# A change to a kernel

A Trainium2 kernel in Tile. Each change is traced through the code before it is run; then its result is given, and at the end why.

## The kernel

This version passes the check below.

~~~python
from contextlib import ExitStack
import concourse.bass as bass
import concourse.tile as tile
from concourse import bass_isa, mybir
from concourse._compat import with_exitstack
from concourse.masks import make_identity
F32 = mybir.dt.float32
BF16 = mybir.dt.bfloat16
F32R = mybir.dt.float32r
F8 = mybir.dt.float8e4
I8 = mybir.dt.int8
I32 = mybir.dt.int32
AF = mybir.ActivationFunctionType
ALU = mybir.AluOpType
AX = mybir.AxisListType
PSUM = bass.MemoryType.PSUM
P = 128
THRESHOLD = 0.05
QMAX = 7.0
EPS = 1e-8
class InOrder:
    def __init__(self, tc, engine):
        self._tc, self._engine = tc, engine
    def __getattr__(self, name):
        make = getattr(self._engine, name)
        return lambda *args, **kw: self._tc.keep_in_program_order(make(*args, **kw))
@with_exitstack
def tile_cond_ternary_ffn(
    ctx: ExitStack,
    tc: tile.TileContext,
    x: bass.AP,
    conditions: bass.AP,
    weights: bass.AP,
    W1: bass.AP,
    b1: bass.AP,
    W2: bass.AP,
    b2: bass.AP,
    out: bass.AP,
):
    nc = tc.nc
    pe, act, dve, pool, sp = (
        InOrder(tc, e) for e in (nc.tensor, nc.scalar, nc.vector, nc.gpsimd, nc.sync)
    )
    B, C, T = x.shape
    S, _, D = weights.shape
    H = W1.shape[0]
    assert 2 * C == P and 2 * D == P and W1.shape[1] == T and C == D
    NT = T // P
    NH = H // P
    PAIRS = 4
    BLK = PAIRS * P
    NB = B // (2 * PAIRS)
    NG = 4
    GH = NH // NG
    WCH = GH * T
    LAG = 2
    const = ctx.enter_context(tc.tile_pool(name="const", bufs=1))
    big = ctx.enter_context(tc.tile_pool(name="big", bufs=22))
    gather = ctx.enter_context(tc.tile_pool(name="gather", bufs=PAIRS))
    half = ctx.enter_context(tc.tile_pool(name="half", bufs=6))
    ps_c = ctx.enter_context(tc.tile_pool(name="ps_c", bufs=2, space=PSUM))
    ps_h = ctx.enter_context(tc.tile_pool(name="ps_h", bufs=2, space=PSUM))
    ps_y = ctx.enter_context(tc.tile_pool(name="ps_y", bufs=1, space=PSUM))
    x_blk = x.rearrange("(n j p) c t -> n (p c) j t", j=PAIRS, p=2)
    out_blk = out.rearrange("(n j p) c t -> n (p c) j t", j=PAIRS, p=2)
    def pair_of_pairs(h):
        return slice(h * PAIRS // 2, (h + 1) * PAIRS // 2)
    def load_x(n):
        xt = big.tile([P, PAIRS, T], F32, tag="big", name=f"xt_{n}")
        for h in range(2):
            js = pair_of_pairs(h)
            sp.dma_start(out=xt[:, js, :], in_=x_blk[n][:, js, :])
        return xt
    first = big.tile([P, 5, max(B, P)], F32, tag="big", name="first")
    cond_i = first[:, 0, :B].bitcast(I32)
    sp.dma_start(out=cond_i, in_=conditions.partition_broadcast(P))
    nat1, nat2 = [], []
    for g in range(NG):
        w = big.tile([P, GH, T], F32, tag="big", name=f"nat1_{g}")
        rows1 = W1[g * GH * P : (g + 1) * GH * P, :].rearrange("(k p) t -> p k t", p=P)
        for ks in [slice(0, GH)] if g < NG - 1 else [slice(0, GH // 2), slice(GH // 2, GH)]:
            sp.dma_start(out=w[:, ks, :], in_=rows1[:, ks, :])
        nat1.append(w)
    x_next = load_x(0)
    b1n = first[:NH, 4, :P]
    sp.dma_start(out=b1n, in_=b1.rearrange("(k p) -> k p", p=P))
    for g in range(NG):
        w = big.tile([P, NT, GH * P], F32, tag="big", name=f"nat2_{g}")
        sp.dma_start(
            out=w,
            in_=W2[:, g * GH * P : (g + 1) * GH * P].rearrange("(i p) h -> p i h", p=P),
        )
        nat2.append(w)
    b2b = const.tile([P, T], F32)
    sp.dma_start(out=b2b, in_=b2.partition_broadcast(P))
    ident_b = const.tile([P, P], BF16)
    make_identity(nc, ident_b)
    ident_f = const.tile([P, P], F32)
    make_identity(nc, ident_f)
    ones_b = const.tile([P, P], BF16)
    pool.memset(ones_b, 1.0)
    ones_f = const.tile([P, P], F32)
    pool.memset(ones_f, 1.0)
    chan = const.tile([P, 1], I32)
    for h in range(2):
        pool.iota(chan[h * C : (h + 1) * C, :], pattern=[[0, 1]], base=0, channel_multiplier=1)
    chan_f = const.tile([P, 1], F32)
    dve.tensor_copy(chan_f, chan)
    rows = const.tile([P, B // 2], I32)
    cond_f = first[:, 1, :B]
    dve.tensor_copy(cond_f, cond_i)
    wrap = first[:, 2, :B]
    dve.tensor_scalar(wrap, cond_f, 0.0, float(S), ALU.is_lt, ALU.mult)
    dve.tensor_tensor(cond_f, cond_f, wrap, ALU.add)
    dve.tensor_scalar(cond_f, cond_f, 0.0, float(S - 1), ALU.max, ALU.min)
    cond_2 = cond_f.rearrange("p (j two) -> p j two", two=2)
    def half_of(h):
        return slice(h * C, (h + 1) * C)
    for h in range(2):
        dve.tensor_scalar(
            rows[half_of(h), :],
            cond_2[half_of(h), :, h],
            float(C),
            chan_f[half_of(h), :],
            ALU.mult,
            ALU.add,
        )
    table = weights.rearrange("s c d -> (s c) d")
    diag = const.tile([P, PAIRS, P], F32)
    pool.memset(diag, 0.0)
    def fetch(n, j):
        pair = n * PAIRS + j
        wg = gather.tile([P, D], F32, tag="wg", name=f"wg_{pair}")
        pool.indirect_dma_start(
            out=wg[:, :],
            out_offset=None,
            in_=table,
            in_offset=bass.IndirectOffsetOnAxis(ap=rows[:, pair : pair + 1], axis=0),
        )
        return wg
    def place(j, wg):
        for h in range(2):
            pool.tensor_copy(diag[half_of(h), j, h * D : (h + 1) * D], wg[half_of(h), :])
    def parts(n):
        return [big.tile([P, NT, BLK], F32R, tag="big", name=f"x{k}_{n}") for k in range(2)]
    def split(src, hi, lo, engine=dve):
        act.copy(hi, src)
        engine.tensor_tensor(lo, src, hi, ALU.subtract)
    def mix(xt, j, pc):
        for c in range(NT):
            pe.matmul(
                out=pc[:, c, :],
                lhsT=xt[:, j, c * P : (c + 1) * P],
                rhs=diag[:, j, :],
                start=True,
                stop=True,
            )
    def condition(n, j, xt, two):
        pc = ps_c.tile([P, NT, P], F32, tag="pc", name=f"pc_{n}_{j}")
        mix(xt, j, pc)
        split(pc, *(t[:, :, j * P : (j + 1) * P] for t in two))
    w1t = big.tile([P, NH, NT, P], F8, tag="big", name="w1t")
    w1t_f = w1t.rearrange("p h c k -> p h (c k)")
    w2t = big.tile([P, NH, T], F8, tag="big", name="w2t")
    def spread(top1, out, wide_top):
        dve.tensor_copy(wide_top, top1.to_broadcast([P, P]))
        tops = ps_c.tile([P, P], F32, tag="pc", name=f"tops_{out.name}")
        pe.transpose(tops, wide_top, ident_f)
        return tops
    def thresholds(w, top, room):
        top1 = const.tile([P, 1], F32, name=f"top1_{w}")
        dve.tensor_reduce(top1, top, AX.X, ALU.max)
        delta = const.tile([P, 1], F32, name=f"delta_{w}")
        tops = spread(top1, delta, room)
        yield
        dve.tensor_reduce(delta, tops, AX.X, ALU.max)
        dve.tensor_scalar(delta, delta, THRESHOLD, None, ALU.mult)
        minus = const.tile([P, 1], F32, name=f"minus_{w}")
        dve.tensor_scalar(minus, delta, -1.0, None, ALU.mult)
        yield delta, minus
    def alpha_of(w, sums, count):
        dve.tensor_scalar(count, count, 1.0, None, ALU.max)
        dve.reciprocal(count, count)
        alpha = const.tile([P, 1], F32, name=f"alpha_{w}")
        dve.tensor_tensor(alpha, sums, count, ALU.mult)
        return alpha
    def turn(dst, src, name):
        pt = ps_c.tile([P, len(src), NT, P], BF16, tag="pc", name=f"pt_{name}")
        for i, tiles in enumerate(src):
            for c, t in enumerate(tiles):
                pe.transpose(pt[:, i, c, :], t, ident_b)
        return lambda engine, dst=dst, i=slice(0, len(src)): (
            engine.copy(dst, pt[:, i], saturate=False)
            if engine is act
            else engine.tensor_copy(dst, pt[:, i], saturate=False)
        )
    def turn1(g, i, sign):
        hc = g * GH + 2 * i
        return turn(
            w1t[:, hc : hc + 2],
            [
                [sign[:, (2 * i + k) * T + c * P :][:, :P] for c in range(NT)]
                for k in range(2)
            ],
            f"1_{g}_{i}",
        )
    def turn2(g, i, sign):
        hc = g * GH + 2 * i
        return turn(
            w2t[:, hc : hc + 2].rearrange("p k (c d) -> p k c d", c=NT),
            [
                [sign[:, c * GH * P + (2 * i + k) * P :][:, :P] for c in range(NT)]
                for k in range(2)
            ],
            f"2_{g}_{i}",
        )
    def flat(w):
        return w.rearrange("p a b -> p (a b)")
    signs = [big.tile([P, 2, WCH], BF16, tag="big", name=f"signs_{i}") for i in range(2)]
    junk = big.tile([P, 2, WCH], BF16, tag="big", name="junk")
    above, above_last = junk[:, 0, :], junk[:, 1, :]
    top_1 = const.tile([P, NG + 1], F32)
    sums1 = const.tile([P, NG], F32)
    def sign1(g):
        act.activation(signs[g // 2][:, g % 2, :], flat(nat1[g]), AF.Sign)
    def abs1(g):
        if g == NG - 1:
            mags.append(big.tile([P, GH, T], F32, tag="big", name="mag"))
        else:
            mags.append(nat1[g])
        act.activation(flat(mags[g]), flat(nat1[g]), AF.Abs)
    mags = []
    idle = ps_h.tile([P, T], F32, tag="ph", name="idle")
    pool.memset(above[:, :T], 1.0)
    for _ in range(64):
        pe.matmul(out=idle, lhsT=ones_b, rhs=above[:, :T], start=True, stop=True)
    def largest1(i, w):
        dve.tensor_reduce(
            top_1[:, i : i + 1], flat(w), AX.X, ALU.max, apply_absolute_value=True
        )
    for g in range(NG - 1):
        largest1(g, nat1[g])
        sign1(g)
        abs1(g)
    for h in range(2):
        largest1(NG - 1 + h, nat1[NG - 1][:, h * GH // 2 : (h + 1) * GH // 2, :])
    fetched = [fetch(0, j) for j in range(PAIRS)]
    for j in range(PAIRS):
        place(j, fetched[j])
    fetched = [fetch(1, j) for j in range(PAIRS)]
    two_next = parts(0)
    pcs = []
    def mix0(j):
        pc = ps_y.tile([P, NT, P], F32, tag=f"py{j}", name=f"pc_0_{j}")
        mix(x_next, j, pc)
        pcs.append(pc)
    def hi0(j):
        act.copy(two_next[0][:, :, j * P : (j + 1) * P], pcs[j])
    def lo0(j):
        part = slice(j * P, (j + 1) * P)
        dve.tensor_tensor(
            two_next[1][:, :, part], pcs[j], two_next[0][:, :, part], ALU.subtract
        )
    find = thresholds("w1", top_1, first[:, 3, :P])
    next(find)
    delta1, minus1 = next(find)
    mix0(0)
    mix0(1)
    hi0(0)
    hi0(1)
    tern1 = {}
    def mask1(g):
        both = big.tile([P, 2, WCH], BF16, tag="big", name=f"tern1_{g}")
        dve.tensor_scalar(both[:, 0, :], flat(mags[g]), delta1, None, ALU.is_gt)
        tern1[g] = both
    def signed1(g):
        both = tern1[g]
        dve.tensor_tensor(
            both[:, 1, :], both[:, 0, :], signs[g // 2][:, g % 2, :], ALU.mult
        )
        return both[:, 1, :]
    def count1(g, number, first, final):
        for i in range(WCH // T):
            pe.matmul(
                out=number,
                lhsT=ones_b,
                rhs=tern1[g][:, 0, i * T : (i + 1) * T],
                start=(first and i == 0),
                stop=(final and i == WCH // T - 1),
            )
    def above1(g):
        act.activation(
            above, flat(mags[g]), AF.Relu, bias=minus1, accum_out=sums1[:, g : g + 1]
        )
    mask1(0)
    signed1(0)
    lo0(0)
    lo0(1)
    mix0(2)
    turned = turn1(0, 0, tern1[0][:, 1, :])
    mix0(3)
    pb = ps_c.tile([P, NH], F32, tag="pc", name="pb")
    pe.transpose(pb, b1n, ident_f[:NH, :NH])
    b1t = const.tile([P, NH], F32)
    w1f0 = big.tile([P, 4, NT, P], F32R, tag="big", name="w1f0")
    turned(act, w1f0[:, 0], 0)
    hi0(2)
    hi0(3)
    turned(act)
    sign1(3)
    lo0(2)
    lo0(3)
    dve.tensor_copy(b1t, pb)
    cond = {0: two_next}
    hidden = {}
    wide1 = {(0, 0): w1f0[:, 0]}
    wide2 = {}
    ypsum = {}
    ys = []
    ymax = const.tile([P, NB + 1, PAIRS], F32)
    alpha = {}
    def widen1(n, hc):
        w = w1f0[:, hc % 4] if n == 0 else w1f[:, hc % 2]
        pool.tensor_copy(w, w1t[:, hc])
        wide1[n, hc] = w
    def widen2(n, hc):
        if n == 0 and hc < NH - LAG:
            w = w2f0[0][:, hc % 4]
        elif n == NB - 1 and hc == NH - 1:
            w = w1f[:, 0].rearrange("p c h -> p (c h)")
        else:
            w = w2f[:, hc % 2]
        pool.tensor_copy(w, w2t[:, hc])
        wide2[n, hc] = w
    def layer1(n, hc, ph, pieces=1):
        w = wide1.pop((n, hc))
        for i in range(pieces):
            part = slice(i * BLK // pieces, (i + 1) * BLK // pieces)
            for c in range(NT):
                for k in range(2):
                    pe.matmul(
                        out=ph[:, part],
                        lhsT=w[:, c, :],
                        rhs=cond[n][k][:, c, part],
                        start=(c == 0 and k == 0),
                        stop=(c == NT - 1 and k == 1),
                    )
    def bend(n, hc, ph, two, hf, engine=dve):
        act.activation(hf, ph, AF.Gelu, bias=b1t[:, hc : hc + 1], scale=alpha[1])
        split(hf, *two, engine)
        hidden[n, hc] = two
    def layer2(n, hc, js=range(PAIRS)):
        two = hidden[n, hc]
        w = wide2[n, hc]
        if hc == 0:
            ypsum[n] = [
                ps_y.tile([P, T], F32, tag=f"py{j}", name=f"py{j}_{n}") for j in range(PAIRS)
            ]
        for j in js:
            for k in range(2):
                pe.matmul(
                    out=ypsum[n][j],
                    lhsT=two[k][:, j * P : (j + 1) * P],
                    rhs=w,
                    start=(hc == 0 and k == 0),
                    stop=(hc == NH - 1 and k == 1),
                )
    def result(n, j):
        if j == 0:
            ys.append(big.tile([P, PAIRS, T], F32, tag="big", name=f"y{n}"))
        dve.scalar_tensor_tensor(
            ys[n][:, j, :], ypsum[n][j], alpha[2], b2b, ALU.mult, ALU.add
        )
    def largest(n, j):
        dve.tensor_reduce(
            ymax[:, n, j : j + 1], ys[n][:, j, :], AX.X, ALU.max, apply_absolute_value=True
        )
    waiting = {}
    pairs0 = {}
    ring = big.tile([P, 4, BLK], F32, tag="big", name="ring")
    def early(hc):
        slot = (hc + 1) % 5
        if slot < 2:
            ph = ps_h.tile([P, BLK], F32, tag="ph", name=f"ph_0_{hc}")
        else:
            ph = ps_y.tile([P, BLK], F32, tag=f"py{slot - 2}", name=f"ph_0_{hc}")
        layer1(0, hc, ph, 2 if hc == 0 else 1)
        waiting[hc] = ph
    def early_bend(hc):
        if hc % 2 == 0:
            pairs0[hc // 2] = big.tile([P, 2, 2, BLK], F32R, tag="big", name=f"h_{hc}")
        h = pairs0[hc // 2]
        bend(
            0,
            hc,
            waiting.pop(hc),
            [h[:, hc % 2, k, :] for k in range(2)],
            ring[:, hc % 4, :],
            pool if hc % 2 == 0 and hc < 10 else dve,
        )
    def alpha_1():
        total = ps_c.tile([P, NG], F32, tag="pc", name="total1")
        pe.matmul(out=total, lhsT=ones_f, rhs=sums1, start=True, stop=True)
        count = const.tile([P, 1], F32, name="count1")
        dve.tensor_reduce(count, number, AX.X, ALU.add)
        count_last = const.tile([P, 1], F32, name="count1_last")
        dve.tensor_reduce(count_last, number_last, AX.X, ALU.add)
        kept = const.tile([P, 1], F32, name="kept1")
        dve.tensor_reduce(kept, total, AX.X, ALU.add)
        dve.scalar_tensor_tensor(kept, count, delta1, kept, ALU.mult, ALU.add)
        dve.tensor_tensor(count, count, count_last, ALU.add)
        alpha[1] = alpha_of("w1", kept, count)
    top_2 = const.tile([P, NG], F32)
    delta = []
    signs2 = {}
    sums2 = const.tile([P, 2, NG], F32)
    def largest2(g):
        dve.tensor_reduce(
            top_2[:, g : g + 1], flat(nat2[g]), AX.X, ALU.max, apply_absolute_value=True
        )
    def signed2(g):
        delta2, minus2 = delta
        both = big.tile([P, 2, WCH], BF16, tag="big", name=f"tern2_{g}")
        signs2[g] = both
        dve.tensor_scalar(both[:, 0, :], flat(nat2[g]), minus2, None, ALU.is_lt)
        yield
        dve.scalar_tensor_tensor(
            both[:, 1, :], flat(nat2[g]), delta2, both[:, 0, :], ALU.is_gt, ALU.subtract
        )
        yield
    def sum2(g):
        both = signs2[g]
        act.activation(
            both[:, 0, :], both[:, 1, :], AF.Square, accum_out=sums2[:, 1, g : g + 1]
        )
        dve.tensor_tensor_reduce(
            out=flat(nat2[g]),
            in0=flat(nat2[g]),
            in1=both[:, 1, :],
            scale=1.0,
            scalar=0.0,
            op0=ALU.mult,
            op1=ALU.add,
            accum_out=sums2[:, 0, g : g + 1],
        )
    def alpha_2():
        total = ps_c.tile([P, 2, NG], F32, tag="pc", name="total2")
        pe.matmul(
            out=total.rearrange("p a g -> p (a g)"),
            lhsT=ones_f,
            rhs=sums2.rearrange("p a g -> p (a g)"),
            start=True,
            stop=True,
        )
        both = const.tile([P, 2], F32, name="both2")
        dve.tensor_reduce(both, total, AX.X, ALU.add)
        alpha[2] = alpha_of("w2", both[:, 0:1], both[:, 1:2])
    widen1(0, 1)
    early(0)
    mask1(1)
    turned = turn1(0, 1, tern1[0][:, 1, :])
    turned(act)
    widen1(0, 2)
    number = ps_y.tile([P, T], F32, tag="py3", name="number")
    count1(0, number, True, False)
    signed1(1)
    abs1(3)
    mask1(2)
    above1(0)
    above1(1)
    early(1)
    turned = turn1(1, 0, tern1[1][:, 1, :])
    count1(1, number, False, False)
    widen1(0, 3)
    mask1(3)
    turned(act)
    above1(2)
    early(2)
    widen1(0, 4)
    dve.tensor_tensor_reduce(
        out=above_last,
        in0=flat(mags[3]),
        in1=tern1[3][:, 0, :],
        scale=1.0,
        scalar=0.0,
        op0=ALU.mult,
        op1=ALU.add,
        accum_out=sums1[:, 3:4],
    )
    turned = turn1(1, 1, tern1[1][:, 1, :])
    count1(2, number, False, True)
    number_last = ps_c.tile([P, T], F32, tag="pc", name="number_last")
    count1(3, number_last, True, True)
    early(3)
    turned(dve)
    widen1(0, 5)
    for j in range(PAIRS):
        place(j, fetched[j])
    alpha_1()
    signed1(2)
    early(4)
    largest2(0)
    early_bend(0)
    x_next = load_x(1)
    two_next = parts(1)
    find = thresholds("w2", top_2, above.bitcast(F32)[:, :P])
    made = {}
    w2f0 = []
    puts = {}
    def put(key):
        puts.pop(key)(act)
    def ahead(hc):
        if hc in (6, 7):
            puts[hc] = turn1(2, hc - 6, tern1[2][:, 1, :])
        if hc in (10, 11):
            puts[hc] = turn1(3, hc - 10, tern1[3][:, 1, :])
        if hc == 14:
            puts["2a"] = turn2(0, 0, signs2[0][:, 1, :])
        if hc == 15:
            puts["2b"] = turn2(0, 1, signs2[0][:, 1, :])
    def behind(hc):
        if hc in (6, 8, 10, 11):
            put({8: 7}.get(hc, hc))
        if hc in (5, 6, 8):
            largest2({5: 1, 6: 2, 8: 3}[hc])
        if hc == 7:
            signed1(3)
        if hc == 10:
            next(find)
            delta.extend(next(find))
            made[0] = signed2(0)
            next(made[0])
        if hc == 11:
            next(made[0])
        if hc == 14:
            put("2a")
        if hc == 15:
            w2f0.append(big.tile([P, 4, T], F32R, tag="big", name="w2f0"))
            widen2(0, 0)
    for hc in range(5, NH):
        ahead(hc)
        early(hc)
        if hc + 1 < NH:
            widen1(0, hc + 1)
        early_bend(hc - 4)
        behind(hc)
    widen2(0, 1)
    early_bend(NH - 4)
    early_bend(NH - 3)
    put("2b")
    made[1] = signed2(1)
    next(made[1])
    early_bend(NH - 2)
    next(made[1])
    early_bend(NH - 1)
    for hc in range(NH - LAG):
        if hc + 2 < NH - LAG:
            widen2(0, hc + 2)
        layer2(0, hc)
        g, i = divmod(hc, GH)
        if g + 1 < NG and i in (1, 2):
            turn2(g + 1, i - 1, signs2[g + 1][:, 1, :])(act)
        if g + 2 < NG:
            if i == 0:
                made[g + 2] = signed2(g + 2)
            if i in (0, 2):
                next(made[g + 2])
        if hc in (1, 3, 5, 7):
            condition(1, hc // 2, x_next, two_next)
        if 8 <= hc < 8 + NG:
            sum2(hc - 8)
    cond[1] = two_next
    w1f = half.tile([P, 2, NT, P], F32R, tag="half", name="w1f")
    w2f = half.tile([P, 2, T], F32R, tag="half", name="w2f")
    hf = half.tile([P, 2, BLK], F32, tag="half", name="hf")
    widen1(1, 0)
    widen2(0, NH - LAG)
    steps = [(n, hc) for n in range(NB) for hc in range(NH)]
    again = []
    dying = [flat(t).bitcast(F32).rearrange("p (j t) -> p j t", j=PAIRS) for t in (w1t_f, w2t)]
    def lend(t, n, hc):
        if n == NB - 1 and hc % (NH // PAIRS) == NH // PAIRS - 1:
            j = hc // (NH // PAIRS)
            sp.dma_start(out=dying[t][:, j, :], in_=x_blk[3 + t][:, j, :])
    for s in range(NH, len(steps)):
        n, hc = steps[s]
        if s + 1 < len(steps):
            widen1(*steps[s + 1])
            lend(0, *steps[s + 1])
        widen2(*steps[s + 1 - LAG])
        lend(1, *steps[s + 1 - LAG])
        if n + 1 < NB:
            if hc == 0:
                x_next = load_x(n + 1)
                two_next = parts(n + 1)
                fetched = []
            if 2 <= hc < 2 + PAIRS:
                fetched.append(fetch(n + 1, hc - 2))
            if 7 <= hc < 7 + PAIRS:
                place(hc - 7, fetched[hc - 7])
        if n == NB - 1 and hc < 3:
            again.append(load_x(hc))
        ph = ps_h.tile([P, BLK], F32, tag="ph", name=f"ph_{n}_{hc}")
        layer1(n, hc, ph)
        two = half.tile([P, 2, BLK], F32R, tag="half", name=f"h_{n}_{hc}")
        bend(n, hc, ph, [two[:, k, :] for k in range(2)], hf[:, hc % 2, :])
        if n + 1 < NB and 8 <= hc < 8 + PAIRS:
            condition(n + 1, hc - 8, x_next, two_next)
            cond[n + 1] = two_next
        if hc == LAG:
            for j in range(PAIRS):
                largest(n - 1, j)
        if s == len(steps) - 1:
            break
        if s == NH + 1:
            alpha_2()
        layer2(*steps[s - LAG])
        if steps[s - LAG][1] == NH - 1:
            for j in range(PAIRS):
                result(n - 1, j)
    n = NB - 1
    widen2(n, NH - 1)
    lend(1, n, NH - 1)
    again += [t for t in dying]
    for _ in range(2):
        again.append(load_x(len(again)))
    dve.tensor_reduce(
        ymax[:, NB, 0:1], ymax[:, : NB - 1].rearrange("p n j -> p (n j)"), AX.X, ALU.max
    )
    for j in range(PAIRS):
        for hc in range(NH - 1 - LAG, NH):
            layer2(n, hc, [j])
        y = ypsum[n][j]
        dve.scalar_tensor_tensor(y, y, alpha[2], b2b, ALU.mult, ALU.add)
        dve.tensor_reduce(
            ymax[:, n, j : j + 1], y, AX.X, ALU.max, apply_absolute_value=True
        )
    ymax1 = const.tile([P, 1], F32)
    dve.tensor_reduce(
        ymax1, ymax.rearrange("p n j -> p (n j)")[:, n * PAIRS : NB * PAIRS + 1], AX.X, ALU.max
    )
    scale = const.tile([P, 1], F32, name="scale")
    tops = spread(ymax1, scale, diag[:, 0, :])
    dve.tensor_reduce(scale, tops, AX.X, ALU.max)
    dve.tensor_scalar(scale, scale, 1.0 / QMAX, EPS, ALU.mult, ALU.add)
    inverse = const.tile([P, 1], F32)
    dve.reciprocal(inverse, scale)
    halves = []
    for i in range(6):
        m, h = len(again) + i // 2, i % 2
        xt = half.tile([P, PAIRS // 2, T], F32, tag="half", name=f"xt_{m}_{h}")
        sp.dma_start(out=xt, in_=x_blk[m][:, pair_of_pairs(h), :])
        halves.append(xt)
    xs = [[xt[:, pair_of_pairs(h), :] for h in range(2)] for xt in again]
    xs += [halves[i : i + 2] for i in (0, 2, 4)]
    quant = flat(diag).bitcast(I8).rearrange("p (k t) -> p k t", k=PAIRS)
    AHEAD = len(xs)
    for n in range(NB):
        while len(xs) < min(AHEAD + 3 * n // 2, NB):
            xt = load_x(len(xs))
            xs.append([xt[:, pair_of_pairs(h), :] for h in range(2)])
        for h in range(2):
            q = quant[:, h * PAIRS // 2 : (h + 1) * PAIRS // 2, :]
            if n < NB - 1:
                y = res = ys[n][:, pair_of_pairs(h), :]
                act.activation(flat(q), flat(y), AF.Identity, scale=inverse)
                dve.scalar_tensor_tensor(
                    flat(y), flat(q), scale, flat(xs[n][h]), ALU.mult, ALU.add
                )
            else:
                res = xs[n][h]
                for k in range(PAIRS // 2):
                    y = ypsum[n][h * PAIRS // 2 + k]
                    act.activation(q[:, k, :], y, AF.Identity, scale=inverse)
                    dve.scalar_tensor_tensor(
                        res[:, k, :], q[:, k, :], scale, res[:, k, :], ALU.mult, ALU.add
                    )
            pool.dma_start(out=out_blk[n][:, pair_of_pairs(h), :], in_=res)
_INS = [
    "x",
    "itok_B_1_198",
    "L0_cond_weights",
    "L0_ffn_W1",
    "L0_ffn_b1",
    "L0_ffn_W2",
    "L0_ffn_b2",
]
def kernel(**inputs):
    import numpy as np
    import concourse.bacc as bacc
    from concourse.bass_utils import run_bass_kernel_spmd
    nc = bacc.Bacc("TRN2", target_bir_lowering=False, num_devices=1)
    arrays, args = {}, []
    for name in _INS:
        a = np.ascontiguousarray(inputs[name])
        arrays[f"in_{name}"] = a
        args.append(
            nc.dram_tensor(
                f"in_{name}", a.shape, mybir.dt.from_np(a.dtype), kind="ExternalInput"
            ).ap()
        )
    shape = inputs["x"].shape
    args.append(nc.dram_tensor("out_0", shape, F32, kind="ExternalOutput").ap())
    with tile.TileContext(nc) as tc:
        tile_cond_ternary_ffn(tc, *args)
    r = run_bass_kernel_spmd(nc, [arrays], core_ids=[0])
    return r.results[0]["out_0"]
~~~

## The check

Each version is built for the chip and then run in the instruction-level simulator with its race detector on. The run must end, and the outputs must be finite and agree with the reference within bounds. A version can fail by a data race, a semaphore race, a deadlock, NaN or inf, wrong values, a read of memory that it has not written, or a refusal by the build. The simulator fills memory that was never written with NaN and refuses most reads of bytes that still belong to an earlier tile. Tile gives a tile its slot at its first write; tiles of one tag take their slots in the order in which the code first writes them, while other ready work may be reordered; a deadlock over slots is found when the kernel is built. The race detector takes semaphore waits and drains, with what follows from them, as order. Queue order serves between TensorE's matmuls and transposes, except in the row-tile case below; on another engine it does not order a compute instruction's write after an earlier compute instruction's read, whatever the distance. It also counts as data races, when nothing orders them, two engines on one PSUM bank and 32-partition quadrant, reads included; two matmuls from different row tiles of one tiling mode into one bank and quadrant; and two Pool instructions in which different Q7 cores both read or both write the same 16 partitions, the cores being counted from each operand's start partition. A wait on an engine's compute instruction covers its earlier compute instructions. Most reads of SBUF or PSUM bytes last written under another tensor's name are refused, padding included.

## Change 1, to the kernel above

~~~diff
--- before.py
+++ after.py
@@ -54,10 +54,12 @@
     GH = NH // NG
     WCH = GH * T
     LAG = 2
+    SEVEN = range(2, 12)
+    HALF = BLK // 2
     const = ctx.enter_context(tc.tile_pool(name="const", bufs=1))
-    big = ctx.enter_context(tc.tile_pool(name="big", bufs=22))
+    big = ctx.enter_context(tc.tile_pool(name="big", bufs=20))
     gather = ctx.enter_context(tc.tile_pool(name="gather", bufs=PAIRS))
-    half = ctx.enter_context(tc.tile_pool(name="half", bufs=6))
+    half = ctx.enter_context(tc.tile_pool(name="half", bufs=10))
     ps_c = ctx.enter_context(tc.tile_pool(name="ps_c", bufs=2, space=PSUM))
     ps_h = ctx.enter_context(tc.tile_pool(name="ps_h", bufs=2, space=PSUM))
     ps_y = ctx.enter_context(tc.tile_pool(name="ps_y", bufs=1, space=PSUM))
@@ -70,7 +72,13 @@
         for h in range(2):
             js = pair_of_pairs(h)
             sp.dma_start(out=xt[:, js, :], in_=x_blk[n][:, js, :])
+        return [xt[:, pair_of_pairs(h), :] for h in range(2)]
+    def half_x(n, h):
+        xt = half.tile([P, PAIRS // 2, T], F32, tag="half", name=f"xt_{n}_{h}")
+        sp.dma_start(out=xt, in_=x_blk[n][:, pair_of_pairs(h), :])
         return xt
+    def split_x(n):
+        return [half_x(n, h) for h in range(2)]
     first = big.tile([P, 5, max(B, P)], F32, tag="big", name="first")
     cond_i = first[:, 0, :B].bitcast(I32)
     sp.dma_start(out=cond_i, in_=conditions.partition_broadcast(P))
@@ -150,7 +158,7 @@
         for c in range(NT):
             pe.matmul(
                 out=pc[:, c, :],
-                lhsT=xt[:, j, c * P : (c + 1) * P],
+                lhsT=xt[j // 2][:, j % 2, c * P : (c + 1) * P],
                 rhs=diag[:, j, :],
                 start=True,
                 stop=True,
@@ -302,8 +310,9 @@
     pb = ps_c.tile([P, NH], F32, tag="pc", name="pb")
     pe.transpose(pb, b1n, ident_f[:NH, :NH])
     b1t = const.tile([P, NH], F32)
-    w1f0 = big.tile([P, 4, NT, P], F32R, tag="big", name="w1f0")
-    turned(act, w1f0[:, 0], 0)
+    wf1 = [half.tile([P, 2, NT, P], F32R, tag="half", name=f"wf1_{i}") for i in range(2)]
+    w1f = [wf1[i // 2][:, i % 2] for i in range(4)]
+    turned(act, w1f[0], 0)
     hi0(2)
     hi0(3)
     turned(act)
@@ -313,23 +322,23 @@
     dve.tensor_copy(b1t, pb)
     cond = {0: two_next}
     hidden = {}
-    wide1 = {(0, 0): w1f0[:, 0]}
+    wide1 = {(0, 0): w1f[0]}
     wide2 = {}
     ypsum = {}
     ys = []
     ymax = const.tile([P, NB + 1, PAIRS], F32)
     alpha = {}
     def widen1(n, hc):
-        w = w1f0[:, hc % 4] if n == 0 else w1f[:, hc % 2]
+        w = w1f[hc % 4] if n == 0 else w1f[hc % 2]
         pool.tensor_copy(w, w1t[:, hc])
         wide1[n, hc] = w
     def widen2(n, hc):
         if n == 0 and hc < NH - LAG:
-            w = w2f0[0][:, hc % 4]
+            w = w2f[hc % 4]
         elif n == NB - 1 and hc == NH - 1:
-            w = w1f[:, 0].rearrange("p c h -> p (c h)")
+            w = flat(w1f[0])
         else:
-            w = w2f[:, hc % 2]
+            w = w2f[hc % 2]
         pool.tensor_copy(w, w2t[:, hc])
         wide2[n, hc] = w
     def layer1(n, hc, ph, pieces=1):
@@ -347,12 +356,19 @@
                     )
     def bend(n, hc, ph, two, hf, engine=dve):
         act.activation(hf, ph, AF.Gelu, bias=b1t[:, hc : hc + 1], scale=alpha[1])
-        split(hf, *two, engine)
+        if engine is None:
+            act.copy(two[0], hf)
+            open_low[n, hc] = lambda: dve.tensor_tensor(two[1], hf, two[0], ALU.subtract)
+        else:
+            split(hf, *two, engine)
         hidden[n, hc] = two
+    open_low = {}
+    def low(n, hc):
+        open_low.pop((n, hc), lambda: None)()
     def layer2(n, hc, js=range(PAIRS)):
         two = hidden[n, hc]
         w = wide2[n, hc]
-        if hc == 0:
+        if n not in ypsum:
             ypsum[n] = [
                 ps_y.tile([P, T], F32, tag=f"py{j}", name=f"py{j}_{n}") for j in range(PAIRS)
             ]
@@ -377,7 +393,8 @@
         )
     waiting = {}
     pairs0 = {}
-    ring = big.tile([P, 4, BLK], F32, tag="big", name="ring")
+    rings = [half.tile([P, 2, BLK], F32, tag="half", name=f"ring_{i}") for i in range(2)]
+    ring = [rings[i // 2][:, i % 2, :] for i in range(4)]
     def early(hc):
         slot = (hc + 1) % 5
         if slot < 2:
@@ -395,7 +412,7 @@
             hc,
             waiting.pop(hc),
             [h[:, hc % 2, k, :] for k in range(2)],
-            ring[:, hc % 4, :],
+            ring[hc % 4],
             pool if hc % 2 == 0 and hc < 10 else dve,
         )
     def alpha_1():
@@ -503,9 +520,10 @@
     early_bend(0)
     x_next = load_x(1)
     two_next = parts(1)
+    wf2 = [half.tile([P, 2, T], F32R, tag="half", name=f"wf2_{i}") for i in range(2)]
+    w2f = [wf2[i // 2][:, i % 2, :] for i in range(4)]
     find = thresholds("w2", top_2, above.bitcast(F32)[:, :P])
     made = {}
-    w2f0 = []
     puts = {}
     def put(key):
         puts.pop(key)(act)
@@ -535,7 +553,6 @@
         if hc == 14:
             put("2a")
         if hc == 15:
-            w2f0.append(big.tile([P, 4, T], F32R, tag="big", name="w2f0"))
             widen2(0, 0)
     for hc in range(5, NH):
         ahead(hc)
@@ -570,11 +587,121 @@
         if 8 <= hc < 8 + NG:
             sum2(hc - 8)
     cond[1] = two_next
-    w1f = half.tile([P, 2, NT, P], F32R, tag="half", name="w1f")
-    w2f = half.tile([P, 2, T], F32R, tag="half", name="w2f")
-    hf = half.tile([P, 2, BLK], F32, tag="half", name="hf")
+    x_next, two_next, fetched = [], [], []
+    hf = ring
     widen1(1, 0)
     widen2(0, NH - LAG)
+    w1p = w1t_f.rearrange("p (k two) m -> p k two m", two=2)
+    a11, a12 = w1p[:, :, 0, : 2 * P], w1p[:, :, 0, 2 * P :]
+    a21, a22 = w1p[:, :, 1, : 2 * P], w1p[:, :, 1, 2 * P :]
+    extra = {}
+    def combine():
+        w1s = big.tile([P, NH // 2, 4, 2 * P], F8, tag="big", name="w1s")
+        extra["w1s"] = w1s
+        s1, s2, s4, s3 = (w1s[:, :, i, :] for i in range(4))
+        for out, in0, in1, op in (
+            (s1, a21, a22, ALU.add),
+            (s2, s1, a11, ALU.subtract),
+            (s4, a12, s2, ALU.subtract),
+            (s3, a11, a21, ALU.subtract),
+        ):
+            dve.tensor_tensor(out, in0, in1, op, saturate=False)
+            yield
+    def groups(k):
+        w1s = extra["w1s"]
+        return (
+            ((0, 0, T, w1t_f[:, 2 * k]),),
+            ((1, 0, T // 2, w1s[:, k, 0]), (1, T // 2, T, w1t_f[:, 2 * k + 1, T // 2 :])),
+            ((2, 0, T, flat(w1s[:, k, 1:3])),),
+            ((3, 0, T // 2, w1s[:, k, 3]),),
+        )
+    def widen7(k, g):
+        for i, lo, hi, src in groups(k)[g]:
+            pool.tensor_copy(flat(w1f[i])[:, lo:hi], src)
+    def parts7(n):
+        return (
+            big.tile([P, 2, NT, HALF], F32R, tag="big", name=f"xb_{n}"),
+            [big.tile([P, 4, 2, HALF], F32R, tag="big", name=f"xt{k}_{n}") for k in range(2)],
+            half.tile([P, 2, 2, HALF], F32R, tag="half", name=f"xl_{n}"),
+        )
+    def condition7(n, j, xt, two):
+        xb, xts, xl = two
+        cols = slice(j * C, (j + 1) * C)
+        pc = ps_c.tile([P, NT, P], F32, tag="pc", name=f"pc_{n}_{j}")
+        mix(xt, j, pc)
+        act.copy(xb[:, 0, :, cols], pc[:, :, :C])
+        act.copy(xl[:, 0, :, cols], pc[:, 2:, C:])
+        t, b12 = extra["t"], extra["b12"]
+        act.copy(b12, pc[:, :2, C:])
+        dve.tensor_tensor(t[:, 0], b12, pc[:, :2, :C], ALU.subtract)
+        dve.tensor_tensor(t[:, 2], pc[:, 2:, C:], b12, ALU.subtract)
+        dve.tensor_tensor(t[:, 1], pc[:, 2:, C:], t[:, 0], ALU.subtract)
+        dve.tensor_tensor(t[:, 3], pc[:, 2:, :C], t[:, 1], ALU.subtract)
+        dve.tensor_tensor(xb[:, 1, :, cols], pc[:, :, :C], xb[:, 0, :, cols], ALU.subtract)
+        dve.tensor_tensor(xl[:, 1, :, cols], pc[:, 2:, C:], xl[:, 0, :, cols], ALU.subtract)
+        t8 = t.rearrange("p a c d -> p (a c) d")
+        hi, lo = (x.rearrange("p a c d -> p (a c) d")[:, :, cols] for x in xts)
+        act.copy(hi, t8)
+        dve.tensor_tensor(lo, t8, hi, ALU.subtract)
+    def product(out, w, b, first):
+        for c in range(2):
+            for k in range(2):
+                pe.matmul(
+                    out=out,
+                    lhsT=w[:, c, :],
+                    rhs=b[k][:, c, :],
+                    start=(first and c == 0 and k == 0),
+                    stop=(c == 1 and k == 1),
+                    skip_group_check=True,
+                )
+    def seven(n, k, behind, second):
+        xb, xts, xl = cond[n]
+        b11, b21 = [xb[:, i, :2] for i in range(2)], [xb[:, i, 2:] for i in range(2)]
+        b22 = [xl[:, i] for i in range(2)]
+        t1, t2, t3, t4 = ([x[:, q] for x in xts] for q in range(4))
+        x, y = extra["xy"] if k % 2 == 0 else extra["xy"][::-1]
+        x, y = x[:, :HALF], y[:, :HALF]
+        z = extra["z"]
+        p4, p5 = z[:, :HALF], z[:, HALF:]
+        def tokens(t):
+            return t.rearrange("p (j h d) -> p h j d", j=PAIRS, h=2)
+        def turned(t):
+            return t.rearrange("p (j d) -> p j d", j=PAIRS)
+        def bend7(i, h):
+            two = half.tile([P, 2, BLK], F32R, tag="half", name=f"h_{n}_{2 * k + i}")
+            bend(n, 2 * k + i, h, [two[:, q, :] for q in range(2)], h, None)
+        ha, hb = hf[0], hf[1]
+        ha_2, hb_2 = tokens(ha), tokens(hb)
+        behind(0)
+        product(x, w1f[0][:, :2], b11, True)
+        act.copy(ha_2[:, 0], turned(x))
+        product(y, w1f[0][:, 2:], b21, True)
+        behind(1)
+        dve.tensor_tensor(ha_2[:, 0], turned(y), ha_2[:, 0], ALU.add)
+        product(p5, w1f[1][:, :2], t1, True)
+        product(p4, w1f[1][:, 2:], t4, False)
+        behind(2)
+        act.copy(hb_2, z.rearrange("p (h j d) -> p h j d", h=2, j=PAIRS))
+        second(0)
+        product(x, w1f[2][:, :2], t2, False)
+        act.copy(ha_2[:, 1], turned(x))
+        second(1)
+        second(2)
+        product(p5, w1f[2][:, 2:], b22, False)
+        dve.tensor_tensor(ha_2[:, 1], turned(p5), ha_2[:, 1], ALU.add)
+        second(3)
+        bend7(0, ha)
+        behind(3)
+        second(4)
+        product(x, w1f[3][:, :2], t3, False)
+        dve.tensor_tensor(
+            hb_2, turned(x).unsqueeze(1).to_broadcast([P, 2, PAIRS, C]), hb_2, ALU.add
+        )
+        low(n, 2 * k)
+        behind(4)
+        for i in range(5, 8):
+            second(i)
+        return lambda: bend7(1, hb)
     steps = [(n, hc) for n in range(NB) for hc in range(NH)]
     again = []
     dying = [flat(t).bitcast(F32).rearrange("p (j t) -> p j t", j=PAIRS) for t in (w1t_f, w2t)]
@@ -582,46 +709,125 @@
         if n == NB - 1 and hc % (NH // PAIRS) == NH // PAIRS - 1:
             j = hc // (NH // PAIRS)
             sp.dma_start(out=dying[t][:, j, :], in_=x_blk[3 + t][:, j, :])
-    for s in range(NH, len(steps)):
+    def eight(s):
         n, hc = steps[s]
         if s + 1 < len(steps):
-            widen1(*steps[s + 1])
-            lend(0, *steps[s + 1])
+            ahead = steps[s + 1]
+            if ahead[0] not in SEVEN:
+                widen1(*ahead)
+                lend(0, *ahead)
+            else:
+                for g in (2, 3, 0):
+                    widen7(0, g)
         widen2(*steps[s + 1 - LAG])
         lend(1, *steps[s + 1 - LAG])
         if n + 1 < NB:
             if hc == 0:
-                x_next = load_x(n + 1)
-                two_next = parts(n + 1)
-                fetched = []
+                x_next.append(load_x(n + 1) if n + 1 < NB - 1 else split_x(n + 1))
+                two_next.append(parts7(n + 1) if n + 1 in SEVEN else parts(n + 1))
             if 2 <= hc < 2 + PAIRS:
                 fetched.append(fetch(n + 1, hc - 2))
             if 7 <= hc < 7 + PAIRS:
-                place(hc - 7, fetched[hc - 7])
-        if n == NB - 1 and hc < 3:
-            again.append(load_x(hc))
+                place(hc - 7, fetched[hc - 7 - PAIRS])
+        if n == NB - 1 and hc == 0:
+            again.append(load_x(0))
+        if n == NB - 1 and hc in (1, 2):
+            again.append(split_x(hc))
         ph = ps_h.tile([P, BLK], F32, tag="ph", name=f"ph_{n}_{hc}")
         layer1(n, hc, ph)
         two = half.tile([P, 2, BLK], F32R, tag="half", name=f"h_{n}_{hc}")
-        bend(n, hc, ph, [two[:, k, :] for k in range(2)], hf[:, hc % 2, :])
+        bend(n, hc, ph, [two[:, k, :] for k in range(2)], hf[hc % 2])
+        if s + 1 < len(steps) and steps[s + 1][0] in SEVEN and n not in SEVEN:
+            widen7(0, 1)
         if n + 1 < NB and 8 <= hc < 8 + PAIRS:
-            condition(n + 1, hc - 8, x_next, two_next)
-            cond[n + 1] = two_next
+            (condition7 if n + 1 in SEVEN else condition)(n + 1, hc - 8, x_next[-1], two_next[-1])
+            cond[n + 1] = two_next[-1]
         if hc == LAG:
             for j in range(PAIRS):
                 largest(n - 1, j)
+        if n + 1 == SEVEN[0]:
+            if hc == 2:
+                mixed = half.tile([P, 2, BLK], F32, tag="half", name="mixed")
+                extra["t"] = mixed[:, 0].rearrange("p (a c d) -> p a c d", a=4, c=2)
+                extra["b12"] = mixed[:, 1, : 2 * C].rearrange("p (c d) -> p c d", c=2)
+                extra["making"] = combine()
+            if hc in (3, 4, 5, 6):
+                next(extra["making"])
         if s == len(steps) - 1:
-            break
+            return
         if s == NH + 1:
             alpha_2()
         layer2(*steps[s - LAG])
         if steps[s - LAG][1] == NH - 1:
             for j in range(PAIRS):
                 result(n - 1, j)
+    def pair(n, k, finish):
+        s = n * NH + 2 * k
+        ahead = (k + 1) % (NH // 2)
+        leaves = ahead == 0 and n + 1 not in SEVEN
+        before = steps[s - 2], steps[s - 1]
+        def second(i):
+            layer2(*before[i // PAIRS], [i % PAIRS])
+            if before[1][1] == NH - 1 and i >= PAIRS:
+                result(n - 1, i - PAIRS)
+        def behind(i):
+            if i == 0:
+                finish()
+                widen2(*before[1])
+                if k == 0:
+                    x_next.append(load_x(n + 1))
+                    two_next.append(parts7(n + 1) if n + 1 in SEVEN else parts(n + 1))
+            if i == 1:
+                low(*before[1])
+                if leaves:
+                    widen1(n + 1, 0)
+                else:
+                    widen7(ahead, 0)
+            if i == 2:
+                if not leaves:
+                    widen7(ahead, 1)
+                if k in (0, 1):
+                    for j in (2 * k, 2 * k + 1):
+                        fetched.append(fetch(n + 1, j))
+                if k in (2, 3):
+                    for j in (2 * k - 4, 2 * k - 3):
+                        place(j, fetched[j - PAIRS])
+            if i == 3:
+                widen2(*steps[s])
+                if not leaves:
+                    widen7(ahead, 2)
+            if i == 4:
+                if not leaves:
+                    widen7(ahead, 3)
+                if 3 <= k < 3 + PAIRS:
+                    make = condition7 if n + 1 in SEVEN else condition
+                    make(n + 1, k - 3, x_next[-1], two_next[-1])
+                    cond[n + 1] = two_next[-1]
+                if k in (1, 2):
+                    for j in (2 * k - 2, 2 * k - 1):
+                        largest(n - 1, j)
+        return seven(n, k, behind, second)
+    s = NH
+    finish = None
+    while s < len(steps):
+        n, hc = steps[s]
+        if n in SEVEN:
+            if s == SEVEN[0] * NH:
+                extra["xy"] = [ps_h.tile([P, BLK], F32, tag="ph", name=f"xy_{i}") for i in range(2)]
+                extra["z"] = ps_c.tile([P, BLK], F32, tag="pc", name="z")
+            finish = pair(n, hc // 2, finish or (lambda: None))
+            s += 2
+        else:
+            if finish is not None:
+                finish()
+                low(*steps[s - 1])
+                finish = None
+            eight(s)
+            s += 1
     n = NB - 1
     widen2(n, NH - 1)
     lend(1, n, NH - 1)
-    again += [t for t in dying]
+    again += [[t[:, pair_of_pairs(h), :] for h in range(2)] for t in dying]
     for _ in range(2):
         again.append(load_x(len(again)))
     dve.tensor_reduce(
@@ -645,20 +851,12 @@
     dve.tensor_scalar(scale, scale, 1.0 / QMAX, EPS, ALU.mult, ALU.add)
     inverse = const.tile([P, 1], F32)
     dve.reciprocal(inverse, scale)
-    halves = []
-    for i in range(6):
-        m, h = len(again) + i // 2, i % 2
-        xt = half.tile([P, PAIRS // 2, T], F32, tag="half", name=f"xt_{m}_{h}")
-        sp.dma_start(out=xt, in_=x_blk[m][:, pair_of_pairs(h), :])
-        halves.append(xt)
-    xs = [[xt[:, pair_of_pairs(h), :] for h in range(2)] for xt in again]
-    xs += [halves[i : i + 2] for i in (0, 2, 4)]
+    xs = again + [split_x(len(again) + i) for i in range(3)]
     quant = flat(diag).bitcast(I8).rearrange("p (k t) -> p k t", k=PAIRS)
     AHEAD = len(xs)
     for n in range(NB):
         while len(xs) < min(AHEAD + 3 * n // 2, NB):
-            xt = load_x(len(xs))
-            xs.append([xt[:, pair_of_pairs(h), :] for h in range(2)])
+            xs.append(load_x(len(xs)))
         for h in range(2):
             q = quant[:, h * PAIRS // 2 : (h + 1) * PAIRS // 2, :]
             if n < NB - 1:
~~~

### Trace

1. Hunks in order.
- `SEVEN = range(2, 12)`, `HALF = 256`; `big` goes 22→20 slots, `half` 6→10.
- `load_x` returns halves; `half_x` and `split_x` are new on tag `half`; `mix` indexes `xt[j // 2][:, j % 2]`.
- `w1f0`, `ring`, `w2f0` leave `big` for pairs of `half` tiles (`wf1`, `rings`, `wf2`), kept for the whole main loop.
- `bend` can defer the low part; `layer2` allocates on `n not in ypsum`.
- New `combine`, `widen7`, `parts7`, `condition7`, `product`, `seven`: tiles `w1s`, `xb`, `xt0/1` (`big`), `xl`, `mixed`, `h_` (`half`), `xy` (`ph`), `z` (`pc`).
- The main loop splits into `eight` and `pair`; the tail uses `split_x`.

2. Shapes. `w2t` `[P, NH, T]` fp8 bitcast to `[P, 4, T]` fp32 gives NH = 16. `turn2` views T as NT blocks and `pc` `[P, NT, P]` fp32 fills one bank at NT = 4, T = 512. A `big` slot is 8 KiB, a `half` slot 4 KiB. NB is not printed; `SEVEN` and `ahead[0] not in SEVEN` fit NB = 16 or at least 13. SBUF: 22×8 + 6×4 = 200 KiB before, 20×8 + 10×4 = 200 KiB after. New tiles: `w1s` 8×4×256 = 8192 B; `xb`, `xt` 2048 fp32 = 8 KiB; `xl`, `mixed` 4 KiB. No slot grows.

3. Is the algebra right? A is W1 (hidden rows 2k, 2k+1; t halves), B splits columns into sample 0 (`:C`) and sample 1 (`C:`). S1 = A21+A22, S2 = S1−A11, S4 = A12−S2, S3 = A11−A21. T1 = B12−B11, T2 = B22−T1 (`t[:, 1]`), T3 = B22−B12 (`t[:, 2]`), T4 = B21−T2 (`t[:, 3]`), the negative of the usual T4. `x` = P1, `y` = P2, so C11 = P1+P2. `hb` takes `z` = (A22·T4, S1·T1). `x` += S2·T2 is U2 and is copied to `ha_2[:, 1]`; `p5` += S4·B22; their sum is C12. `x` += S3·T3 is U3, added to both halves of `hb`: C21 = U3 − P4, C22 = U3 + P5. The `hb_2` copy precedes the S4 product into `p5`. All four blocks match. The S values are integers from −4 to 4, exact in fp8.

4. Written-bits. The Trainium skill, "PSUM — Partial Sum Buffer", states that `first_mm` clears the bits of the whole bank, and a matmul without it overwrites where the bit is clear. `product(p5, ..., True)` clears `z`'s bank; `product(p4, ..., False)` finds columns 0:256 clear and overwrites, then adds. The later `p5` product finds its bits set and adds. `x` and `y` sit in separate `ph` banks, each opened with `True`, and `last_mm` changes nothing. The accumulation holds.

5. Widening order. In `eight` at (1,15), `widen7(0, g)` for g = 2, 3, 0 precedes `layer1(1,15)`, which reads `w1f[1]`; `widen7(0, 1)` follows it. In `pair`, `behind(1)` rewrites `w1f[0]` after both its products, `behind(2)` `w1f[1]`, `behind(3)` `w1f[2]`, `behind(4)` `w1f[3]`. `widen2(*before[1])` writes `w2f[1]` before `second(4)`; `widen2(*steps[s])` writes `w2f[0]` after `second(3)`. At (2,0), `wide2[1,14]` comes from s = 31. At (12,0), `finish()` and `low` run, and `eight` widens (11,15). Each operand is written before its read.

6. `place` in `pair`: k = 2 places 0, 1; k = 3 places 2, 3 at `behind(2)`, before `make(..., 0)` at `behind(4)`. `fetched[j - 4]` picks the newest four. In `eight`, `place(1)` at hc = 8 precedes `condition7(j = 0)` and touches another `j`. Order is sound.

7. PSUM operands in `condition7`: every `dve.tensor_tensor` has one input from `pc` and one from SBUF; `b12` is staged by `act.copy`. In `seven`, the DVE adds take one PSUM input. Two engines on `pc`, `x` or `z` share a bank within one tensor, which the framework serializes. `pc` tag: `z` holds one of two slots, `pc_n_j` rotate through the other. `z` is first written in pair (2,0); `total2` and `pc_2_*` are finished by then.

8. Do the 10 `half` slots suffice? Permanent: `wf1` 2, `rings` 2, `wf2` 2, `mixed` 1 = 7, leaving 3. In block 1 at hc = 8: `bend` writes `h_1_8` while `h_1_6` and `h_1_7` are live, since `layer2(*steps[s - LAG])` for hc 6 comes later in the step. That makes 10. `condition7(2, 0)` then writes `xl_2` by `act.copy`, which waits for `h_1_6` to be released.

9. `h_1_6` is released by `layer2(1,6)` on PE, after `mix` and `layer1(1,8)` in program order; it needs only Pool's `widen2` and `ypsum`. None of these waits on the blocked `act.copy`. It runs, and `xl_2` gets the slot. Count now: 7 + `xl_2` + `h_1_7` + `h_1_8` = 10.

10. hc = 9: PE runs `layer1(1,9)`; ACT runs Gelu, then `act.copy(hi, src)` into `h_1_9`, which needs `h_1_7` freed by `layer2(1,7)`. PE order in this step: `layer1(1,9)`, `mix` into `pc_2_1`, `layer2(1,7)`. `pc_2_1` has a free `pc` slot, as `z` is not yet written. `layer2(1,7)` runs and `h_1_9` is written. At hc = 10, `pc_2_2` needs `pc_2_0`'s slot, long free; `layer2(1,8)` frees the slot for `h_1_10`. At hc = 11, `pc_2_3` needs `pc_2_1`, finished. Block 1 drains, with stalls.

11. Pair steady state, (2,3): 7 + `xl_2` = 8, plus `h_4`, and `finish()` writes `h_5`: 10. `second(0..3)` releases `h_4`; `low(n, 2k)` and the copy in `bend7(0, ha)` write `h_6`: 10. `behind(4)` runs `condition7(3, 0)`, whose `act.copy(xl[:, 0, ...])` needs a slot; `h_5` frees after `second(5..7)` on PE, which follow `mix` and need nothing from ACT. `xl_3` gets it: 7 + `xl_2` + `xl_3` + `h_6` = 10.

12. Pair (2,4), `behind(0)`: `finish()` runs `bend7(1, hb)`, whose `act.copy(two[0], hf)` is the first write of `h_2_7` and needs a slot. The candidates are `h_6`, released after `second(3)`, and `xl_2`, read until pair (2,7). PE order in `seven`: `product(x)`, `product(y)`, `product(p5)`, `product(p4)`, `second(0)`, then `product(x, w1f[2][:, :2], t2, False)`, then `second(1)`, `second(2)`, `product(p5, w1f[2][:, 2:], b22, False)` and `second(3)`. That second product into `x` must follow `act.copy(ha_2[:, 0], turned(x))`, which reads `x`. The copy stands behind the blocked `h_2_7` copy on ACT, and `InOrder` keeps both engines in program order. So `h_2_7` waits for `second(3)`, `second(3)` waits behind the `x` product, the product waits for the ACT copy, and the copy waits behind `h_2_7`. The seven permanent tiles are used in later pairs, so none frees. The demand is 7 + 2 + 2 = 11 against 10.

13. Is `big` met earlier? The start-up drops `w1f0`, `ring` and `w2f0` against two lost slots. Block 1 adds `w1s` and one more tile in `parts7`; `nat2`, `pairs0` and `signs2` are released by then. In block 2: `w1t`, `w2t`, `w1s`, 6 parts, one x, two `ys`, far under 20. A shortage there would also be a deadlock.

14. Weighing. The algebra, written-bits and widening order close. The cycle of step 12 holds on every schedule and is found when the kernel is built, ahead of any simulator fault. A builder refusal of the fp8 `tensor_tensor` or the broadcast operand is not shown by the printed lines. The forecast is a slot deadlock on tag `half` at pair (2,4).

Verdict before the run: it deadlocks (chance of passing: 6 in 100).

### Result

The version passed the check. It also gave the right result on a Trainium2 chip.

## Why change 1 passed

A near version read memory that it had not written, or went out of bounds:

~~~text
RuntimeError: Attempt to read data for psum tensor py0_2_1595 (id: 83) accessed memory that's potentially conflicting with
  - py0_2_1563 (line 373, id: 80)
~~~

From that version to this one:

~~~diff
--- before.py
+++ after.py
@@ -369,5 +369,5 @@
         two = hidden[n, hc]
         w = wide2[n, hc]
-        if hc == 0:
+        if n not in ypsum:
             ypsum[n] = [
                 ps_y.tile([P, T], F32, tag=f"py{j}", name=f"py{j}_{n}") for j in range(PAIRS)
@@ -668,8 +668,7 @@
         def turned(t):
             return t.rearrange("p (j d) -> p j d", j=PAIRS)
-        chunks = []
-        for i in range(2):
+        def bend7(i, h):
             two = half.tile([P, 2, BLK], F32R, tag="half", name=f"h_{n}_{2 * k + i}")
-            chunks.append([two[:, q, :] for q in range(2)])
+            bend(n, 2 * k + i, h, [two[:, q, :] for q in range(2)], h, None)
         ha, hb = hf[0], hf[1]
         ha_2, hb_2 = tokens(ha), tokens(hb)
@@ -691,7 +690,7 @@
         product(p5, w1f[2][:, 2:], b22, False)
         dve.tensor_tensor(ha_2[:, 1], turned(p5), ha_2[:, 1], ALU.add)
-        bend(n, 2 * k, ha, chunks[0], ha, None)
+        second(3)
+        bend7(0, ha)
         behind(3)
-        second(3)
         second(4)
         product(x, w1f[3][:, :2], t3, False)
@@ -703,7 +702,5 @@
         for i in range(5, 8):
             second(i)
-        def later():
-            bend(n, 2 * k + 1, hb, chunks[1], hb, None)
-        return later
+        return lambda: bend7(1, hb)
     steps = [(n, hc) for n in range(NB) for hc in range(NH)]
     again = []
~~~

The forecast deadlock lay in the pool `half`, with 10 slots. The deciding rule is that a tile holds its slot only until its last access. The main loop uses `hf[hc % 2]`, `hf[0], hf[1]` and `w2f[hc % 2]`, which all lie in `ring_0` and `wf2_0`. `ring_1` is last used by `early_bend(NH - 1)` and `wf2_1` by `layer2(0, 11)`. Five tiles stay: `wf1_0`, `wf1_1`, `ring_0`, `wf2_0` and `mixed`. At pair (2,4), `xl_2`, `xl_3`, `h_2_6` and `h_2_7` bring the count to 9, so `finish()` gets its slot.

The line `if n not in ypsum:` closes the other risk. `second(i)` calls `layer2` once per `j`, so chunk `hc = 0` of block 2 takes four calls. With `if hc == 0:` each call made four new tiles and replaced `ypsum[2]`. `second(0)` wrote the first set's `py0_2` with `start` true. `second(4)` then accumulated without `start` into the fourth set's `py0_2`, which nothing had written. `ps_y` has `bufs=1`, so those bytes still belonged to the first set's tile. The message names two tiles called `py0_2`, `py0_2_1595` against `py0_2_1563`, and only the fourth set's and the first set's tiles of that name are ever accessed. The simulator refuses such a read. The near version on a chip: not run.

The trace in hindsight. Step 8 went wrong: "Permanent: `wf1` 2, `rings` 2, `wf2` 2, `mixed` 1 = 7, leaving 3." It assumed that both tiles of each pair stay live. The lines `ring = [rings[i // 2][:, i % 2, :] ...]`, `ha, hb = hf[0], hf[1]` and `w = w2f[hc % 2]` show that indices 2 and 3 are not used after block 0. The count is 5.

Every total in steps 8 to 12 is therefore at least two too high, and their stalls are not forced. Step 12's "7 + 2 + 2 = 11" is 9, so the cycle never forms. Its claim that all seven tiles are used in later pairs is false, and so is step 14's claim that the cycle holds on every schedule. Step 1's "kept for the whole main loop" is false for `ring_1` and `wf2_1`.

Step 13 counted only block 2. The `ys` tiles live to the end, so block 10 holds 10 `ys`, 3 weight tiles, 6 parts and one x. That is 20 of 20, which fits exactly.

Step 7 says that every `dve.tensor_tensor` in `condition7` has one input from `pc`. The last one, `dve.tensor_tensor(lo, t8, hi, ALU.subtract)`, takes both inputs from SBUF; this does no harm. No step tested `if n not in ypsum:`.

To carry over. When one tile is split into several behind a list of views, find each tile's last access from the indices actually used before counting it as holding a slot. When a function that allocates accumulator tiles begins to be called once per piece, check that the allocation still happens once per accumulation group.
